# A change to a kernel

A Trainium2 kernel in Tile for eight cores. Each change is traced through the code before it is run; then its result is given, and at the end why.

## The inputs

From the reference program:

~~~python
kernel_name = 'mk_seq_postln_d1_jaxref_r4_49c945'
_drawn_inputs = setup_float32
def setup_float32(seed: int=0):
    np.random.seed(seed)
    _w = jnp.asarray
    def _L0_attn_setup():
        import jax, jax.numpy as jnp
        import numpy as np
        DIM_MODEL = 512
        DQK = 64
        DV = 64
        NUM_HEADS = 32
        NUM_GROUPS = 8
        H_PER_G = NUM_HEADS // NUM_GROUPS
        ROPE_THETA = 10000.0
        RMS_EPS = 1e-06
        def _rope(x):
            d = x.shape[-1]
            s = x.shape[-2]
            inv_freq = 1.0 / ROPE_THETA ** (jnp.arange(0, d, 2, dtype=jnp.float32) / d)
            ang = jnp.arange(s, dtype=jnp.float32)[:, None] * inv_freq[None, :]
            cos, sin = (jnp.cos(ang), jnp.sin(ang))
            x1, x2 = (x[..., :d // 2], x[..., d // 2:])
            return jnp.concatenate([x1 * cos - x2 * sin, x2 * cos + x1 * sin], axis=-1)
        key = jax.random.key(0)
        k1, k2, k3 = jax.random.split(key, 3)
        b, s = (2, 512)
        concat = NUM_HEADS * DQK + NUM_GROUPS * (DQK + DV)
        x = jax.random.normal(k1, (b, s, DIM_MODEL), dtype=jnp.float32)
        w_in = jax.random.normal(k2, (concat, DIM_MODEL), dtype=jnp.float32) * DIM_MODEL ** (-0.5)
        w_out = jax.random.normal(k3, (DIM_MODEL, NUM_HEADS * DV), dtype=jnp.float32) * (NUM_HEADS * DV) ** (-0.5)
        rms_w = jnp.ones((DIM_MODEL,), dtype=jnp.float32)
        return {'x': x, 'w_in': w_in, 'w_out': w_out, 'rms_w': rms_w}
    _L0_attn_in = _L0_attn_setup()
    def _L0_ffn_setup():
        import jax, jax.numpy as jnp
        import numpy as np
        def ternary_quantize(t, threshold, scale):
            return jnp.where(t > threshold, scale, jnp.where(t < -threshold, -scale, 0.0)).astype(t.dtype)
        key = jax.random.key(0)
        k1, k2, k3 = jax.random.split(key, 3)
        B, S, D = (4, 1024, 512)
        x = jax.random.normal(k1, (B, S, D), dtype=jnp.float32)
        weight = jax.random.normal(k2, (D, D), dtype=jnp.float32) * 0.02
        rram_variation = jax.random.normal(k3, (D, D), dtype=jnp.float32) * 0.05
        return {'x': x, 'weight': weight, 'rram_variation': rram_variation}
    _L0_ffn_in = _L0_ffn_setup()
    _d = {'L0_attn_x': _L0_attn_in['x'], 'L0_attn_w_in': _L0_attn_in['w_in'], 'L0_attn_w_out': _L0_attn_in['w_out'], 'L0_attn_rms_w': _L0_attn_in['rms_w'], 'L0_ffn_weight': _L0_ffn_in['weight'], 'L0_ffn_rram_variation': _L0_ffn_in['rram_variation']}
    _x0 = _d['L0_attn_x']
    _d['L0_attn_x'] = jax.random.normal(jax.random.fold_in(jax.random.key(0), 1), (2, 1024, 512), dtype=_x0.dtype)
    del _x0
    return _d
def setup_float32(seed=0):
    import zlib
    import numpy as np
    out = dict(_drawn_inputs(seed))
    spreads = {'L0_attn_rms_w': (1.0, 0.2)}
    factors = {}
    for name, (base, spread) in spreads.items():
        noise = np.random.default_rng([zlib.crc32(name.encode()), seed]).standard_normal(out[name].shape)
        drawn = base * np.exp(spread * noise) if base else spread * noise
        out[name] = jnp.asarray(drawn.astype(out[name].dtype))
    for name, factor in factors.items():
        out[name] = (out[name] * factor).astype(out[name].dtype)
    return out
def setup_inputs():
    return {k: jnp.asarray(v).astype(jnp.bfloat16) for k, v in setup_float32(0).items()}
~~~

## The kernel

This version passes the check below.

~~~python
import numpy as np
import ml_dtypes
from concourse import mybir, bass
from concourse.libnrt import (PhysicalAddress, get_dma_mask_from_physical, logical_to_physical_core_id)
ET = mybir.EngineType
SAFE = float((8 * 64) ** 2)
AF = mybir.ActivationFunctionType
OP = mybir.AluOpType
BF = mybir.dt.bfloat16
F32 = mybir.dt.float32
bf16 = ml_dtypes.bfloat16
def input_shard_spec():
    return {
        "L0_attn_x": ("core_a", None, None),
        "L0_attn_w_out": (None, ("core_b", "hbm")),
    }
def _peer(arm, r):
    lg = arm.logical - arm.logical % 8 + r
    ph = logical_to_physical_core_id(lg, arm.node_id_4, trn_type="TRN2")
    pa = PhysicalAddress.from_phys(ph, node_id=arm.node_id_4)
    return pa, get_dma_mask_from_physical(int(arm) % 128, ph)
def _pick(mask, lo, n):
    e = [k for k in range(16) if mask >> k & 1]
    return sum(1 << k for k in e[lo:lo + n])
def _tables():
    d, s = 64, 1024
    inv = 1.0 / 10000.0 ** (np.arange(0, d, 2, dtype=np.float32) / d)
    ang = np.arange(s, dtype=np.float32)[:, None] * inv[None, :].astype(np.float32)
    cos, sin = np.cos(ang).T, np.sin(ang).T
    c = np.concatenate([cos] * 4, 0)
    sn = np.concatenate([-sin, sin, -sin, sin], 0)
    ident = np.eye(128, dtype=np.float32)
    rot = np.zeros((128, 128), np.float32)
    for m in range(128):
        rot[m ^ 32, m] = 1.0
    half = (np.arange(128)[:, None] // 64 == np.arange(128)[None, :] // 64).astype(np.float32)
    pair = 0.5 * (np.arange(128)[:, None] % 64 == np.arange(128)[None, :] % 64)
    return c.astype(bf16), sn.astype(bf16), np.concatenate([ident, rot, 2 * ident, half], 1).astype(bf16), pair.astype(np.float32)
def kernel(tc, ins, outs):
    nc = tc.nc
    x, w_in, w_out = ins["L0_attn_x"], ins["L0_attn_w_in"], ins["L0_attn_w_out"]
    rms_w, fw, fv = ins["L0_attn_rms_w"], ins["L0_ffn_weight"], ins["L0_ffn_rram_variation"]
    out = outs[0]
    tcos, tsin, tmat, tpair = _tables()
    dcos = nc.inline_tensor(tcos, name="tcos")
    dsin = nc.inline_tensor(tsin, name="tsin")
    dmat = nc.inline_tensor(tmat, name="tmat")
    dpair = nc.inline_tensor(tpair, name="tpair")
    def mm(o, l, r, start, stop):
        nc.tensor.matmul(o, lhsT=l, rhs=r, start=start, stop=stop, skip_group_check=True)
    with (
        tc.tile_pool(name="const", bufs=1) as cp,
        tc.tile_pool(name="work", bufs=2) as wp,
        tc.tile_pool(name="psS", bufs=2, space=bass.MemoryType.PSUM) as psS,
        tc.tile_pool(name="psO", bufs=2, space=bass.MemoryType.PSUM) as psO,
        tc.tile_pool(name="psM", bufs=2, space=bass.MemoryType.PSUM) as psM,
        tc.manual_schedule(engines={ET.PE, ET.Activation, ET.SP, ET.Pool}),
    ):
        xT = cp.tile([128, 4, 1024], BF, name="xT")
        wraw = cp.tile([128, 4, 768], BF, name="wraw")
        rw = cp.tile([128, 4], BF, name="rw")
        mats = cp.tile([128, 512], BF, name="mats")
        ident, rotm, ident2, half = (mats[:, i * 128:(i + 1) * 128] for i in range(4))
        cosT = cp.tile([128, 1024], BF, name="cosT")
        sinT = cp.tile([128, 1024], BF, name="sinT")
        x0 = cp.tile([128, 2, 512], BF, name="x0")
        nc.scalar.dma_start(out=mats[:], in_=dmat[:, :])
        nc.scalar.dma_start(out=x0[:], in_=x[0, 0:256, :].rearrange("(j p) m -> p j m", p=128))
        sq4 = nc.sync.partition_id() % 4
        nc.sync.dma_start_transpose(out=wraw[:, :, 512:640], in_=w_in[bass.ds(sq4 * 128 + 2048, 128), :])
        nc.sync.dma_start_transpose(out=wraw[:, :, 0:512], in_=w_in[bass.ds(sq4 * 512, 512), :])
        nc.sync.dma_start_transpose(out=wraw[:, :, 640:768], in_=w_in[bass.ds(sq4 * 128 + 2560, 128), :])
        nc.scalar.dma_start(out=rw[:], in_=rms_w[:].rearrange("(k p) -> p k", p=128))
        nc.scalar.dma_start(out=cosT[:, 0:256], in_=dcos[:, 0:256])
        nc.scalar.dma_start(out=sinT[:, 0:256], in_=dsin[:, 0:256])
        nc.scalar.preload_act_table_set("natural_log_exp_and_others")
        for b in range(1, 4):
            nc.sync.dma_start_transpose(out=xT[:, :, b * 256:(b + 1) * 256], in_=x[0, b * 256:(b + 1) * 256, :])
        nc.sync.dma_start(out=cosT[:, 256:1024], in_=dcos[:, 256:1024])
        nc.sync.dma_start(out=sinT[:, 256:1024], in_=dsin[:, 256:1024])
        woT = cp.tile([128, 4, 512], BF, name="woT")
        fT = cp.tile([128, 4, 512], BF, name="fT")
        vT = cp.tile([128, 4, 512], BF, name="vT")
        nc.sync.dma_start_transpose(out=woT[:], in_=w_out[:, :])
        nc.sync.dma_start_transpose(out=fT[:], in_=fw[:, :])
        nc.sync.dma_start_transpose(out=vT[:], in_=fv[:, :])
        pair = cp.tile([128, 128], F32, name="pair")
        nc.sync.dma_start(out=pair[:], in_=dpair[:, :])
        xres = [cp.tile([128, 512 if e == 0 else 256], BF, name=f"xres{e}") for e in range(3)]
        nc.sync.dma_start(out=xres[0][:], in_=x[0, bass.ds(sq4 * 128, 128), :])
        for e in (1, 2):
            for o in range(2):
                nc.sync.dma_start(out=xres[e][64 * o:64 * o + 64, :],
                                  in_=x[0, bass.ds(sq4 * 64 + 256 + 256 * e, 64), o * 256:(o + 1) * 256])
        eps5 = cp.tile([128, 1], F32, name="eps5")
        eps6 = cp.tile([128, 1], F32, name="eps6")
        nc.vector.memset(eps5[:], 1e-5)
        nc.vector.memset(eps6[:], 1e-6)
        ln33 = cp.tile([128, 1], F32, name="ln33")
        nc.vector.memset(ln33[:], float(np.log(0.33)))
        ones = cp.tile([128, 128], BF, name="ones")
        nc.vector.memset(ones[:], 1.0)
        zeros = cp.tile([128, 512], BF, name="zeros")
        nc.vector.memset(zeros[:], 0.0)
        v1 = cp.tile([128, 8, 2, 65], BF, name="v1")
        nc.vector.memset(v1[:, :, :, 64:65], 1.0)
        rcv = [cp.tile([128, 4, 512 if e == 0 else 256], BF, name=f"rcv{e}") for e in range(3)]
        g = [cp.tile([128, 8 if e == 0 else 4, 512], BF, name=f"g{e}") for e in range(3)]
        pslow = cp.tile([128, 8, 512], BF, name="pslow")
        nc.gpsimd.memset(pslow[:], 0.0)
        fast = cp.tile([128, 1], F32, name="fast")
        nc.vector.memset(fast[:], 1.0)
        for e in range(3):
            nc.gpsimd.memset(g[e][:], 0.0)
        wT = cp.tile([128, 4, 768], BF, name="wT")
        qk = cp.tile([128, 5, 1024], BF, name="qk")
        ob = cp.tile([128, 8, 512], BF, name="ob")
        oT = cp.tile([128, 4, 1024], BF, name="oT")
        wfT = cp.tile([128, 4, 512], BF, name="wfT")
        def scale_w(part):
            for k in range(4):
                if part == "q":
                    o = wT[:, k, 0:512].rearrange("p (h g d) -> p g h d", h=4, g=2)
                    i = wraw[:, k, 0:512].rearrange("p (g h d) -> p g h d", h=4, g=2)
                else:
                    c = 512 if part == "k" else 640
                    o, i = wT[:, k, c:c + 128], wraw[:, k, c:c + 128]
                nc.vector.tensor_scalar(out=o, in0=i, scalar1=rw[:, k:k + 1], scalar2=None, op0=OP.mult)
        rb, cs, s4s, qss, qrs = {}, {}, {}, {}, {}
        def prep0(b):
            bs = slice(b * 256, (b + 1) * 256)
            if b == 0:
                pt = psM.tile([128, 4, 256], BF, name="ptx", tag="M")
                for j in range(2):
                    for k in range(4):
                        nc.tensor.transpose(pt[:, k, j * 128:(j + 1) * 128], x0[:, j, k * 128:(k + 1) * 128], ident)
                nc.vector.tensor_copy(out=xT[:, :, bs], in_=pt[:])
            sq = wp.tile([128, 4, 256], BF, name="sq")
            nc.scalar.activation(out=sq[:], in_=xT[:, :, bs], func=AF.Square)
            s2 = wp.tile([128, 2, 256], BF, name="s2")
            nc.vector.tensor_tensor(out=s2[:], in0=sq[:, 0:2, :], in1=sq[:, 2:4, :], op=OP.add)
            s4 = wp.tile([128, 256], BF, name="s4")
            nc.vector.tensor_tensor(out=s4[:], in0=s2[:, 0, :], in1=s2[:, 1, :], op=OP.add)
            s4s[b] = s4
        def prep1(b):
            bs = slice(b * 256, (b + 1) * 256)
            s4 = s4s.pop(b)
            ps = psM.tile([128, 258], F32, name="pss", tag="M")
            mm(ps[:, 0:256], ones[:], s4[:], True, True)
            for j in range(2):
                mm(ps[:, 256 + j:257 + j], s4[:, j * 128:(j + 1) * 128], ones[:, 0:1], True, True)
            lr = wp.tile([128, 258], F32, name="lr")
            nc.scalar.activation(out=lr[:], in_=ps[:], func=AF.Ln, scale=1.0 / 512, bias=eps6[:])
            r = cp.tile([128, 258], F32, name=f"rb{b}")
            nc.scalar.activation(out=r[:], in_=lr[:], func=AF.Exp, scale=-0.5)
            c = cp.tile([128, 2, 256], BF, name=f"cs{b}")
            eng = nc.gpsimd if b else nc.vector
            eng.tensor_tensor(out=c[:, 0, :], in0=cosT[:, bs], in1=r[:, 0:256], op=OP.mult)
            eng.tensor_tensor(out=c[:, 1, :], in0=sinT[:, bs], in1=r[:, 0:256], op=OP.mult)
            rb[b], cs[b] = r, c
        def feats(f):
            return slice(512, 640) if f == 0 else slice((f - 1) * 128, f * 128)
        def proj(b, f0, n):
            bs = slice(b * 256, (b + 1) * 256)
            ps = psM.tile([128, 512], F32, name="ps", tag="M")
            for j in range(n):
                for k in range(4):
                    mm(ps[:, j * 256:(j + 1) * 256], wT[:, k, feats(f0 + j)], xT[:, k, bs], k == 0, k == 3)
            if n == 1:
                for j in range(2):
                    for k in range(4):
                        mm(ps[:, 256 + j * 128:384 + j * 128], xT[:, k, b * 256 + j * 128:b * 256 + (j + 1) * 128],
                           wT[:, k, 640:768], k == 0, k == 3)
            if b not in qss:
                qss[b] = wp.tile([128, 5, 256], BF, name="qs")
            nc.scalar.copy(out=qss[b][:, f0:f0 + n, :], in_=ps[:, 0:n * 256].rearrange("p (j t) -> p j t", j=n))
            if n == 1:
                for j in range(2):
                    nc.vector.tensor_scalar(out=v1[:, 2 * b + j, :, 0:64],
                                            in0=ps[:, 256 + j * 128:384 + j * 128].rearrange("p (g d) -> p g d", g=2),
                                            scalar1=rb[b][:, 256 + j:257 + j], scalar2=None, op0=OP.mult)
        def rotate(b):
            qrs[b] = wp.tile([128, 5, 256], BF, name="qr")
            for i in range(4):
                nc.sync.dma_start(out=qrs[b][32 * i:32 * i + 32], in_=qss[b][32 * (i ^ 1):32 * (i ^ 1) + 32])
        def rope(b, f0, n):
            bs = slice(b * 256, (b + 1) * 256)
            qs = qss[b][:, f0:f0 + n, :]
            if b in qrs:
                pr = qrs[b][:, f0:f0 + n, :]
            else:
                pt = psM.tile([128, 512], F32, name="pr", tag="M")
                mm(pt[:, 0:n * 256], rotm, qs.rearrange("p j t -> p (j t)"), True, True)
                pr = pt[:, 0:n * 256].rearrange("p (j t) -> p j t", j=n)
            c = cs[b]
            cb = c[:, 0, :].unsqueeze(1).to_broadcast([128, n, 256])
            sb = c[:, 1, :].unsqueeze(1).to_broadcast([128, n, 256])
            t1 = wp.tile([128, 5, 256], BF, name="t1")
            nc.vector.tensor_tensor(out=t1[:, 0:n], in0=qs, in1=cb, op=OP.mult)
            t2 = wp.tile([128, 5, 256], BF, name="t2")
            nc.vector.tensor_tensor(out=t2[:, 0:n], in0=pr, in1=sb, op=OP.mult)
            nc.vector.tensor_tensor(out=qk[:, f0:f0 + n, bs], in0=t1[:, 0:n], in1=t2[:, 0:n], op=OP.add)
        def ffn_weights(a):
            t = wp.tile([128, 512], BF, name="ft")
            nc.vector.tensor_scalar(out=t[:], in0=fT[:, a, :], scalar1=0.2, scalar2=None, op0=OP.is_gt)
            u = wp.tile([128, 512], BF, name="fu")
            nc.vector.tensor_scalar(out=u[:], in0=fT[:, a, :], scalar1=-0.2, scalar2=None, op0=OP.is_lt)
            nc.vector.tensor_tensor(out=u[:], in0=u[:], in1=t[:], op=OP.subtract)
            nc.vector.tensor_scalar(out=t[:], in0=vT[:, a, :], scalar1=-1 / 0.6, scalar2=None, op0=OP.mult)
            nc.vector.tensor_tensor(out=wfT[:, a, :], in0=u[:], in1=t[:], op=OP.add)
        its = [(c, h, i) for c in range(4) for h in range(4) for i in range(c + 1)]
        P, po = {}, {}
        def qk_it(n):
            c, h, i = its[n]
            diag = i == 0
            pair = c if diag else i - 1
            s = psS.tile([128, 2, 512], F32, name="s", tag="S")
            for sub in range(2):
                kb = 2 * pair + sub
                q0 = 128 if diag and sub else 0
                for gg in range(2):
                    sl = slice(64 * gg, 64 * gg + 64)
                    mm(s[:, gg, sub * 256:sub * 256 + 256 - q0], qk[sl, 0, kb * 128:(kb + 1) * 128],
                       qk[sl, 1 + h, c * 256 + q0:(c + 1) * 256], True, True)
            m = 384 if diag else 512
            p = wp.tile([128, 2, 512], BF, name="p", bufs=5)
            nc.scalar.activation(out=p[:, :, 0:m], in_=s[:, :, 0:m], func=AF.Exp, scale=0.125)
            if diag:
                pd = p[:].rearrange("p g (s q) -> p g s q", s=2)[:, :, :, 0:128]
                nc.gpsimd.affine_select(out=pd, in_=pd, pattern=[[0, 2], [0, 2], [1, 128]], base=0,
                                        channel_multiplier=-1, compare_op=OP.is_ge, fill=0.0)
            P[n] = p
        def pv_it(n):
            c, h, i = its[n]
            diag = i == 0
            pair = c if diag else i - 1
            if diag:
                po[c, h] = psO.tile([128, 2, 2, 65], F32, name="po")
            p = P.pop(n)
            first = diag
            for sub in range(2):
                for gg in range(2):
                    for qb in range(2):
                        if diag and sub and not qb:
                            continue
                        col = sub * 256 + (0 if diag and sub else qb * 128)
                        mm(po[c, h][:, gg, qb, :], p[:, gg, col:col + 128], v1[:, 2 * pair + sub, gg, :], first, i == c)
                        first = False
            if i == c:
                o = po.pop((c, h))
                rl = wp.tile([128, 2, 2, 1], F32, name="rl")
                nc.vector.reciprocal(out=rl[:], in_=o[:, :, :, 64:65])
                nc.vector.tensor_tensor(
                    out=ob[:, 2 * c:2 * c + 2, :].rearrange("p q (g h d) -> p g q h d", g=2, h=4)[:, :, :, h, :],
                    in0=o[:, :, :, 0:64], in1=rl[:].to_broadcast([128, 2, 2, 64]), op=OP.mult)
        sqs = {}
        mxs = cp.tile([128, 2, 4], F32, name="mxs")
        def squares(b):
            bs = slice(b * 256, (b + 1) * 256)
            s2 = wp.tile([128, 5, 256], BF, name="sqk", bufs=1)
            nc.scalar.activation(out=s2[:], in_=qk[:, :, bs], func=AF.Square)
            sqs[b] = wp.tile([128, 5, 128], BF, name="am")
            nc.vector.tensor_tensor(out=sqs[b][:], in0=s2[:, :, 0:128], in1=s2[:, :, 128:256], op=OP.max)
        def extent(b):
            am = sqs.pop(b)
            mq = psM.tile([128, 512], F32, name="mq", tag="M")
            mm(mq[:], half, am[:, 1:5, :], True, True)
            nc.vector.reduce_max(out=mxs[:, 0, b:b + 1], in_=mq[:], axis=mybir.AxisListType.X)
            mk = psM.tile([128, 128], F32, name="mk", tag="M")
            mm(mk[:], half, am[:, 0, :], True, True)
            nc.vector.reduce_max(out=mxs[:, 1, b:b + 1], in_=mk[:], axis=mybir.AxisListType.X)
        def extent_max():
            m = wp.tile([128, 2, 1], F32, name="mm")
            nc.vector.reduce_max(out=m[:], in_=mxs[:], axis=mybir.AxisListType.X)
            safe = wp.tile([128, 1], BF, name="safe")
            nc.vector.tensor_scalar(out=safe[:], in0=m[:, 0, :], scalar1=m[:, 1, :], scalar2=SAFE, op0=OP.mult, op1=OP.is_le)
            go["safe"] = safe
        cnt = cp.tile([128, 1], mybir.dt.int32, name="cnt")
        def vote():
            n = psM.tile([128, 1], F32, name="n", tag="M")
            mm(n[:], ones[:], go["safe"][:], True, True)
            nc.vector.tensor_copy(out=cnt[:], in_=n[:])
        def fence():
            rv = nc.values_load(cnt[0:1, 0:1], min_val=0, max_val=128)
            with tc.If(rv < 128, preferred_fallthrough_block=False):
                mask = wraw[:].rearrange("p a b -> p (a b)")[:, 0:1920]
                nc.vector.memset(mask, 0.0)
                nc.gpsimd.affine_select(out=mask, in_=mask, pattern=[[-1, 1920]], base=896, channel_multiplier=1,
                                        compare_op=OP.is_ge, fill=-3e38)
                kz = xT[:, 0:2, :]
                nc.vector.memset(kz, 0.0)
                for gg in range(2):
                    sl = slice(64 * gg, 64 * gg + 64)
                    nc.vector.tensor_copy(out=kz[sl, gg, :], in_=qk[sl, 0, :])
                with tc.For_i(0, 8, 1) as t:
                    with tc.For_i(0, 4, 1) as h:
                        for gg in range(2):
                            s = psS.tile([128, 1024], F32, name="s", tag="S")
                            for k0 in (0, 512):
                                mm(s[:, k0:k0 + 512], qk[:, bass.ds(h + 1, 1), bass.ds(t * 128, 128)], kz[:, gg, k0:k0 + 512], True, True)
                            sc = wp.tile([128, 1024], F32, name="sc", bufs=1)
                            nc.vector.tensor_tensor(out=sc[:], in0=s[:], in1=mask[:, bass.ds(896 - t * 128, 1024)], op=OP.add)
                            mx = wp.tile([128, 1], F32, name="mx")
                            nc.vector.reduce_max(out=mx[:], in_=sc[:], axis=mybir.AxisListType.X)
                            nc.vector.tensor_scalar(out=mx[:], in0=mx[:], scalar1=-0.125, scalar2=None, op0=OP.mult)
                            pr = wp.tile([128, 1024], BF, name="ps_", bufs=1)
                            l = wp.tile([128, 1], F32, name="l")
                            nc.scalar.activation(out=pr[:], in_=sc[:], func=AF.Exp, scale=0.125, bias=mx[:], accum_out=l[:])
                            pt = psM.tile([128, 8, 128], BF, name="ptl", tag="M")
                            for k in range(8):
                                nc.tensor.transpose(pt[:, k, :], pr[:, k * 128:(k + 1) * 128], ident)
                            pT = wp.tile([128, 8, 128], BF, name="pT", bufs=1)
                            nc.vector.tensor_copy(out=pT[:], in_=pt[:])
                            o = psO.tile([128, 64], F32, name="o", tag="po")
                            for k in range(8):
                                mm(o[:], pT[:, k, :], v1[:, k, gg, 0:64], k == 0, k == 7)
                            nc.vector.reciprocal(out=l[:], in_=l[:])
                            nc.vector.tensor_scalar(out=ob[:, bass.ds(t, 1), bass.ds(h * 64 + gg * 256, 64)], in0=o[:].unsqueeze(1),
                                                    scalar1=l[:], scalar2=None, op0=OP.mult)
                for k in range(4):
                    with tc.For_i(0, 8, 1) as t:
                        pt = psM.tile([128, 128], BF, name="ptt", tag="M")
                        nc.tensor.transpose(pt[:], ob[:, bass.ds(t, 1), k * 128:(k + 1) * 128], ident)
                        nc.vector.tensor_copy(out=oT[:, k, bass.ds(t * 128, 128)], in_=pt[:])
                with tc.For_i(0, 8, 1) as t:
                    ps = psM.tile([128, 512], F32, name="pw", tag="M")
                    for k in range(4):
                        mm(ps[:], oT[:, k, bass.ds(t * 128, 128)], woT[:, k, :], k == 0, k == 3)
                    nc.vector.tensor_copy(out=pslow[:, bass.ds(t, 1), :], in_=ps[:].unsqueeze(1))
                nc.vector.tensor_copy(out=snd[0][:], in_=pslow[:, 0:4, :])
                nc.vector.memset(qk[:], 0.0)
                nc.vector.memset(fast[:], 0.0)
        def turn(c, hp, pool=psM, tag="M"):
            pt = pool.tile([128, 2, 256], BF, name="pt", tag=tag)
            for gg in range(2):
                for qb in range(2):
                    o = gg * 256 + hp * 128
                    nc.tensor.transpose(pt[:, gg, qb * 128:(qb + 1) * 128], ob[:, 2 * c + qb, o:o + 128], ident)
            nc.vector.tensor_copy(out=oT[:].rearrange("p (g hp) t -> p hp g t", g=2)[:, hp, :, c * 256:(c + 1) * 256], in_=pt[:])
        def stats(z, halves, res):
            st = wp.tile([128, 6], F32, name="st")
            nc.vector.bn_stats(out=st[:], in_=z)
            mv = wp.tile([128, 2], F32, name="mv")
            nc.vector.bn_aggr(out=mv[:], in_=st[:])
            lv = wp.tile([128, 1], F32, name="lv")
            if not halves:
                yield
                nc.scalar.activation(out=lv[:], in_=mv[:, 1:2], func=AF.Ln, bias=eps5[:])
                res.extend([mv[:, 0:1], lv])
                return
            nc.vector.scalar_tensor_tensor(out=mv[:, 1:2], in0=mv[:, 0:1], scalar=mv[:, 0:1], in1=mv[:, 1:2],
                                           op0=OP.mult, op1=OP.add)
            yield
            pm = psM.tile([128, 2], F32, name="pm", tag="M")
            mm(pm[:], pair[:], mv[:], True, True)
            m2 = wp.tile([128, 2], F32, name="m2")
            nc.vector.tensor_copy(out=m2[:], in_=pm[:])
            nv = wp.tile([128, 1], F32, name="nv")
            nc.vector.scalar_tensor_tensor(out=nv[:], in0=m2[:, 0:1], scalar=m2[:, 0:1], in1=m2[:, 1:2],
                                           op0=OP.mult, op1=OP.subtract)
            yield
            nc.scalar.activation(out=lv[:], in_=nv[:], func=AF.Ln, scale=-1.0, bias=eps5[:])
            res.extend([m2[:, 0:1], lv])
        with tc.tile_pool(name="keep", bufs=1) as kp:
          go = {}
          snd = {}
          go["F"], go["Kx"], go["Kv"] = fence, extent_max, vote
          def run(tokens):
            for t in tokens.split():
                f, arg = t[0], t[1:]
                if f == "q":
                    qk_it(int(arg))
                elif f == "p":
                    pv_it(int(arg))
                elif f in "ABC":
                    proj(int(arg), 2 * "ABC".index(f), 2 if f != "C" else 1)
                elif f in "abc":
                    rope(int(arg), 2 * "abc".index(f), 2 if f != "c" else 1)
                elif f == "x":
                    squares(int(arg))
                elif f == "y":
                    extent(int(arg))
                elif f == "R":
                    rotate(int(arg))
                elif f == "r":
                    rope(int(arg), 0, 5)
                elif f == "W":
                    pw = psM.tile([128, 512], F32, name="pw", tag="M")
                    for _ in range(int(arg)):
                        mm(pw[:], ones[:], zeros[:], True, True)
                elif f == "s":
                    prep0(int(arg))
                elif f == "S":
                    prep1(int(arg))
                elif f == "w":
                    scale_w(arg)
                elif f == "f":
                    ffn_weights(int(arg))
                elif f == "T":
                    turn(int(arg[0]), int(arg[1]))
                else:
                    go[t]()
          run("W12 s0 wk S0 wq A0 wv B0 s1 a0 C0 b0 s2 c0 S1 A1 B1 s3 q0 C1 R1 q1 S2 A2 q2 q3 p0 p1 x0 B2 r1 C2 R2 p2 p3 S3")
          run("q4 q5 A3 q6 q7 p4 p5 x1 B3 r2 q8 q9 p6 p7 y0 C3 R3 q10 q11 p8 p9 x2 y1 T00 T01 q12 q13 p10 p11 r3 y2")
          with tc.collective(replica_groups=[list(range(8))],
                             shared_outs=[t[:] for t in rcv + g], sems=6) as cc:
            def part0(e, t, ks=(0, 2, 1, 3)):
                t0 = (0, 512, 768)[e] + t * 128
                if (e, t) not in go:
                    go[e, t] = psM.tile([128, 512], F32, name="pw", tag="M")
                ps = go[e, t]
                for k in ks:
                    mm(ps[:], oT[:, k, t0:t0 + 128], woT[:, k, :], k == 0, k == 3)
            def part1(e, t, eng):
                if e not in snd:
                    snd[e] = kp.tile([128, 4 if e == 0 else 2, 512], BF, name=f"snd{e}")
                ps = go.pop((e, t))
                if e:
                    nc.vector.scalar_tensor_tensor(out=snd[e][:, t, :], in0=ps[:], scalar=fast[:], in1=pslow[:, 2 * e + 2 + t, :],
                                                   op0=OP.mult, op1=OP.add)
                else:
                    (nc.scalar.copy if eng == "a" else nc.vector.tensor_copy)(out=snd[e][:, t, :], in_=ps[:])
            def send(e):
                for arm in tc.SwitchCoreId([ET.Pool]):
                    me = arm.logical % 8
                    tr = []
                    def put(s, d, pa, mask):
                        tr.append(bass.RemoteDMATransfer(
                            srcs=[bass.Src(s)], dsts=[bass.Dst(d, rid=pa.rid, pnc=pa.pnc, write_sem=cc.sems[e].sem)],
                            dma_engine_mask=mask))
                    for i in range(4):
                        pa, m = _peer(arm, me - me % 4 + i)
                        if e == 0:
                            put(snd[e][:, i, :], rcv[e][:, me % 4, :], pa, _pick(m, 4 * i, 4))
                        else:
                            for o in range(2):
                                put(snd[e][64 * (i % 2):64 * (i % 2) + 64, i // 2, o * 256:(o + 1) * 256],
                                    rcv[e][64 * o:64 * o + 64, me % 4, :], pa, _pick(m, 4 * i + 2 * o, 2))
                    cc.remote_dma_fused(tr)
                cc.wait_inc(cc.sems[e], 16, acquire=[rcv[e][:]], expected_ns=3500)
            def tail(e):
                halves = e > 0
                w = 256 if halves else 512
                z = psM.tile([128, 512], F32, name="z", tag="M")[:, 0:w]
                mm(z, ident2, xres[e][:], True, False)
                for i in range(4):
                    mm(z, ident, rcv[e][:, i, :], False, i == 3)
                if e < 2:
                    zs = wp.tile([128, 512], F32, name="zs")[:, 0:w]
                    nc.scalar.copy(out=zs, in_=z)
                    z = zs
                yield
                res = []
                yield from stats(z, halves, res)
                mean, lv = res
                th = wp.tile([128, 1], F32, name="th")
                nc.scalar.activation(out=th[:], in_=lv[:], func=AF.Exp, scale=0.5, bias=ln33[:])
                rs = wp.tile([128, 1], F32, name="rs")
                nc.scalar.activation(out=rs[:], in_=lv[:], func=AF.Exp, scale=-0.5)
                yield
                lo = wp.tile([128, 1], F32, name="lo")
                nc.vector.tensor_tensor(out=lo[:], in0=mean, in1=th[:], op=OP.subtract)
                a = wp.tile([128, 512], BF, name="a")[:, 0:w]
                nc.vector.tensor_scalar(out=a, in0=z, scalar1=mean, scalar2=th[:], op0=OP.subtract, op1=OP.is_gt)
                nq = wp.tile([128, 512], BF, name="nq")[:, 0:w]
                nc.vector.scalar_tensor_tensor(out=nq, in0=z, scalar=lo[:], in1=a, op0=OP.is_lt, op1=OP.subtract)
                x1 = wp.tile([128, 512], F32, name="x1")[:, 0:w]
                nc.vector.tensor_scalar(out=x1, in0=z, scalar1=mean, scalar2=rs[:], op0=OP.subtract, op1=OP.mult)
                yield
                pt = psM.tile([128, 4, 128], BF, name="pt2", tag="M")
                for k in range(w // 128):
                    nc.tensor.transpose(pt[:, k, :], nq[:, k * 128:(k + 1) * 128], ident)
                nqT = wp.tile([128, 4, 128], BF, name="nqT")
                nc.vector.tensor_copy(out=nqT[:, 0:w // 128, :], in_=pt[:, 0:w // 128, :])
                yield
                hp = psM.tile([128, 512], F32, name="hp", tag="M")[:, 0:w]
                for k in range(4):
                    if halves:
                        for o in range(2):
                            mm(hp[64 * o:64 * o + 64], nqT[:, k % 2, 64 * (k // 2):64 * (k // 2) + 64],
                               wfT[:, k, o * 256:(o + 1) * 256], k == 0, k == 3)
                    else:
                        mm(hp, nqT[:, k, :], wfT[:, k, :], k == 0, k == 3)
                z2 = wp.tile([128, 512], F32, name="z2")[:, 0:w]
                nc.vector.scalar_tensor_tensor(out=z2, in0=hp, scalar=0.3, in1=x1, op0=OP.mult, op1=OP.add)
                res = []
                yield from stats(z2, halves, res)
                mean, lv = res
                rs = wp.tile([128, 1], F32, name="rs2")
                nc.scalar.activation(out=rs[:], in_=lv[:], func=AF.Exp, scale=-0.5)
                yield
                o_ = kp.tile([128, w], BF, name=f"o{e}")
                nc.vector.tensor_scalar(out=o_[:], in0=z2, scalar1=mean, scalar2=rs[:], op0=OP.subtract, op1=OP.mult)
                yield
                for arm in tc.SwitchCoreId([ET.Pool]):
                    me = arm.logical % 8
                    pa, m = _peer(arm, 0)
                    q = me % 4
                    tr = []
                    for o in range(2):
                        if halves:
                            s = o_[64 * o:64 * o + 64, :]
                            d = g[e][64 * (q % 2):64 * (q % 2) + 64, 2 * (me // 4) + q // 2, o * 256:(o + 1) * 256]
                        else:
                            s, d = o_[:, o * 256:(o + 1) * 256], g[e][:, me, o * 256:(o + 1) * 256]
                        tr.append(bass.RemoteDMATransfer(
                            srcs=[bass.Src(s)], dsts=[bass.Dst(d, rid=pa.rid, pnc=pa.pnc, write_sem=cc.sems[3 + e].sem)],
                            dma_engine_mask=_pick(m, 4 * o, 4)))
                    cc.remote_dma_fused(tr)
                    if me == 0:
                        cc.wait_inc(cc.sems[3 + e], 64, acquire=[g[e][:]], expected_ns=3500)
                r0, n = ((0, 4), (512, 2), (768, 2))[e]
                for b in range(2):
                    nc.sync.dma_start(out=out[b, r0:r0 + n * 128, :].rearrange("(j p) m -> p j m", p=128),
                                      in_=g[e][:, n * b:n * b + n, :])
            for e in range(3):
                it = tail(e)
                go[f"t{e}"] = lambda it=it: next(it, None)
                go[f"X{e}"] = lambda e=e: send(e)
                for t in range(4):
                    go[f"m{e}{t}"] = lambda e=e, t=t: part0(e, t)
                    go[f"e{e}{t}a"] = lambda e=e, t=t: part1(e, t, "a")
                    go[f"e{e}{t}v"] = lambda e=e, t=t: part1(e, t, "v")
            go["g2"] = lambda: [part0(2, t, (0, 2)) for t in range(2)]
            go["G2"] = lambda: [part0(2, t, (1, 3)) for t in range(2)]
            go["U3"] = lambda: turn(3, 1, psS, "S")
            run("q14 q15 p12 p13 T10 T11 f0 x3 q16 q17 p14 p15 m00 e00a f1 y3 Kx q18 q19 p16 p17 m01 e01v f2 Kv q20 q21 p18 p19 m02 e02a f3 "
                "q22 q23 p20 p21 p22 p23 m03 e03v F X0 q24 q25 T20 T21")
            run("q26 q27 p24 p25 m10 e10v m11 e11v X1 q28 q29 p26 p27 t0 t0 q30 q31 p28 p29 t0 t0 q32 q33 t1 p30 p31 t0 t0 t1 q34 q35 t1 p32 p33 t0 t0 t1 t0 "
                "q36 q37 t0 t1 p34 p35 t0 t1 t0 T30 q38 q39 t0 t1 p36 p37 t1 t1 t1 p38 t1 p39 t1 g2 t1 t1 t1 t1 U3 t1 t1 t1 G2 e20v e21v X2 " + "t0 t1 " * 6 + "t2 " * 20)
~~~

## The check

Each version is built for the chip and then run in the instruction-level simulator with its race detector on. The run must end, and the outputs must be finite and agree with the reference within bounds. A version can fail by a data race, a semaphore race, a deadlock, NaN or inf, wrong values, a read of memory that it has not written, or a refusal by the build. The simulator fills memory that was never written with NaN and refuses most reads of bytes that still belong to an earlier tile. Tile gives a tile its slot at its first write; tiles of one tag take their slots in the order in which the code first writes them, while other ready work may be reordered; a deadlock over slots is found when the kernel is built.

## Change 1, to the kernel above

~~~diff
--- before.py
+++ after.py
@@ -3,7 +3,7 @@
 from concourse import mybir, bass
 from concourse.libnrt import (PhysicalAddress, get_dma_mask_from_physical, logical_to_physical_core_id)
 ET = mybir.EngineType
-SAFE = float((8 * 64) ** 2)
+SAFE = 1e18
 AF = mybir.ActivationFunctionType
 OP = mybir.AluOpType
 BF = mybir.dt.bfloat16
@@ -106,49 +106,51 @@
         nc.vector.memset(v1[:, :, :, 64:65], 1.0)
         rcv = [cp.tile([128, 4, 512 if e == 0 else 256], BF, name=f"rcv{e}") for e in range(3)]
         g = [cp.tile([128, 8 if e == 0 else 4, 512], BF, name=f"g{e}") for e in range(3)]
-        pslow = cp.tile([128, 8, 512], BF, name="pslow")
-        nc.gpsimd.memset(pslow[:], 0.0)
-        fast = cp.tile([128, 1], F32, name="fast")
-        nc.vector.memset(fast[:], 1.0)
         for e in range(3):
             nc.gpsimd.memset(g[e][:], 0.0)
-        wT = cp.tile([128, 4, 768], BF, name="wT")
+        wT = cp.tile([128, 6, 4, 128], BF, name="wT")
         qk = cp.tile([128, 5, 1024], BF, name="qk")
         ob = cp.tile([128, 8, 512], BF, name="ob")
         oT = cp.tile([128, 4, 1024], BF, name="oT")
         wfT = cp.tile([128, 4, 512], BF, name="wfT")
-        def scale_w(part):
-            for k in range(4):
-                if part == "q":
-                    o = wT[:, k, 0:512].rearrange("p (h g d) -> p g h d", h=4, g=2)
-                    i = wraw[:, k, 0:512].rearrange("p (g h d) -> p g h d", h=4, g=2)
-                else:
-                    c = 512 if part == "k" else 640
-                    o, i = wT[:, k, c:c + 128], wraw[:, k, c:c + 128]
-                nc.vector.tensor_scalar(out=o, in0=i, scalar1=rw[:, k:k + 1], scalar2=None, op0=OP.mult)
         rb, cs, s4s, qss, qrs = {}, {}, {}, {}, {}
+        def scale_w(f):
+            if f in (0, 5):
+                o, i = wT[:, f], wraw[:, :, 512 + 128 * (f // 5):640 + 128 * (f // 5)]
+                nc.vector.tensor_tensor(out=o, in0=i, in1=rw[:].unsqueeze(2).to_broadcast([128, 4, 128]), op=OP.mult)
+            else:
+                for g_ in range(2):
+                    c = g_ * 256 + (f - 1) * 64
+                    nc.vector.tensor_tensor(out=wT[:, f, :, 64 * g_:64 * g_ + 64], in0=wraw[:, :, c:c + 64],
+                                            in1=rw[:].unsqueeze(2).to_broadcast([128, 4, 64]), op=OP.mult)
         def prep0(b):
             bs = slice(b * 256, (b + 1) * 256)
+            sq = wp.tile([128, 4, 256], BF, name="sq")
             if b == 0:
                 pt = psM.tile([128, 4, 256], BF, name="ptx", tag="M")
                 for j in range(2):
                     for k in range(4):
                         nc.tensor.transpose(pt[:, k, j * 128:(j + 1) * 128], x0[:, j, k * 128:(k + 1) * 128], ident)
+                nc.scalar.activation(out=sq[:], in_=pt[:], func=AF.Square)
                 nc.vector.tensor_copy(out=xT[:, :, bs], in_=pt[:])
-            sq = wp.tile([128, 4, 256], BF, name="sq")
+                s4s[b] = sq
+                return
             nc.scalar.activation(out=sq[:], in_=xT[:, :, bs], func=AF.Square)
             s2 = wp.tile([128, 2, 256], BF, name="s2")
             nc.vector.tensor_tensor(out=s2[:], in0=sq[:, 0:2, :], in1=sq[:, 2:4, :], op=OP.add)
-            s4 = wp.tile([128, 256], BF, name="s4")
-            nc.vector.tensor_tensor(out=s4[:], in0=s2[:, 0, :], in1=s2[:, 1, :], op=OP.add)
+            s4 = wp.tile([128, 1, 256], BF, name="s4")
+            nc.vector.tensor_tensor(out=s4[:], in0=s2[:, 0:1, :], in1=s2[:, 1:2, :], op=OP.add)
             s4s[b] = s4
         def prep1(b):
             bs = slice(b * 256, (b + 1) * 256)
             s4 = s4s.pop(b)
+            nk = s4.shape[1]
             ps = psM.tile([128, 258], F32, name="pss", tag="M")
-            mm(ps[:, 0:256], ones[:], s4[:], True, True)
+            for k in range(nk):
+                mm(ps[:, 0:256], ones[:], s4[:, k, :], k == 0, k == nk - 1)
             for j in range(2):
-                mm(ps[:, 256 + j:257 + j], s4[:, j * 128:(j + 1) * 128], ones[:, 0:1], True, True)
+                for k in range(nk):
+                    mm(ps[:, 256 + j:257 + j], s4[:, k, j * 128:(j + 1) * 128], ones[:, 0:1], k == 0, k == nk - 1)
             lr = wp.tile([128, 258], F32, name="lr")
             nc.scalar.activation(out=lr[:], in_=ps[:], func=AF.Ln, scale=1.0 / 512, bias=eps6[:])
             r = cp.tile([128, 258], F32, name=f"rb{b}")
@@ -158,19 +160,17 @@
             eng.tensor_tensor(out=c[:, 0, :], in0=cosT[:, bs], in1=r[:, 0:256], op=OP.mult)
             eng.tensor_tensor(out=c[:, 1, :], in0=sinT[:, bs], in1=r[:, 0:256], op=OP.mult)
             rb[b], cs[b] = r, c
-        def feats(f):
-            return slice(512, 640) if f == 0 else slice((f - 1) * 128, f * 128)
         def proj(b, f0, n):
             bs = slice(b * 256, (b + 1) * 256)
             ps = psM.tile([128, 512], F32, name="ps", tag="M")
             for j in range(n):
                 for k in range(4):
-                    mm(ps[:, j * 256:(j + 1) * 256], wT[:, k, feats(f0 + j)], xT[:, k, bs], k == 0, k == 3)
+                    mm(ps[:, j * 256:(j + 1) * 256], wT[:, f0 + j, k, :], xT[:, k, bs], k == 0, k == 3)
             if n == 1:
                 for j in range(2):
                     for k in range(4):
                         mm(ps[:, 256 + j * 128:384 + j * 128], xT[:, k, b * 256 + j * 128:b * 256 + (j + 1) * 128],
-                           wT[:, k, 640:768], k == 0, k == 3)
+                           wT[:, 5, k, :], k == 0, k == 3)
             if b not in qss:
                 qss[b] = wp.tile([128, 5, 256], BF, name="qs")
             nc.scalar.copy(out=qss[b][:, f0:f0 + n, :], in_=ps[:, 0:n * 256].rearrange("p (j t) -> p j t", j=n))
@@ -210,6 +210,7 @@
             nc.vector.tensor_tensor(out=wfT[:, a, :], in0=u[:], in1=t[:], op=OP.add)
         its = [(c, h, i) for c in range(4) for h in range(4) for i in range(c + 1)]
         P, po = {}, {}
+        rls = cp.tile([128, 4, 4, 4], F32, name="rls")
         def qk_it(n):
             c, h, i = its[n]
             diag = i == 0
@@ -248,40 +249,29 @@
                         first = False
             if i == c:
                 o = po.pop((c, h))
-                rl = wp.tile([128, 2, 2, 1], F32, name="rl")
-                nc.vector.reciprocal(out=rl[:], in_=o[:, :, :, 64:65])
+                rl = rls[:, c, h].rearrange("p (g q o) -> p g q o", g=2, q=2)
+                nc.vector.reciprocal(out=rl, in_=o[:, :, :, 64:65])
                 nc.vector.tensor_tensor(
                     out=ob[:, 2 * c:2 * c + 2, :].rearrange("p q (g h d) -> p g q h d", g=2, h=4)[:, :, :, h, :],
-                    in0=o[:, :, :, 0:64], in1=rl[:].to_broadcast([128, 2, 2, 64]), op=OP.mult)
-        sqs = {}
-        mxs = cp.tile([128, 2, 4], F32, name="mxs")
-        def squares(b):
-            bs = slice(b * 256, (b + 1) * 256)
-            s2 = wp.tile([128, 5, 256], BF, name="sqk", bufs=1)
-            nc.scalar.activation(out=s2[:], in_=qk[:, :, bs], func=AF.Square)
-            sqs[b] = wp.tile([128, 5, 128], BF, name="am")
-            nc.vector.tensor_tensor(out=sqs[b][:], in0=s2[:, :, 0:128], in1=s2[:, :, 128:256], op=OP.max)
-        def extent(b):
-            am = sqs.pop(b)
-            mq = psM.tile([128, 512], F32, name="mq", tag="M")
-            mm(mq[:], half, am[:, 1:5, :], True, True)
-            nc.vector.reduce_max(out=mxs[:, 0, b:b + 1], in_=mq[:], axis=mybir.AxisListType.X)
-            mk = psM.tile([128, 128], F32, name="mk", tag="M")
-            mm(mk[:], half, am[:, 0, :], True, True)
-            nc.vector.reduce_max(out=mxs[:, 1, b:b + 1], in_=mk[:], axis=mybir.AxisListType.X)
-        def extent_max():
-            m = wp.tile([128, 2, 1], F32, name="mm")
-            nc.vector.reduce_max(out=m[:], in_=mxs[:], axis=mybir.AxisListType.X)
+                    in0=o[:, :, :, 0:64], in1=rl.to_broadcast([128, 2, 2, 64]), op=OP.mult)
+        cnt = cp.tile([128, 2], mybir.dt.int32, name="cnt")
+        parts = ((0, 3), (3, 4))
+        def check(i):
+            a, b = parts[i]
+            v = rls[:, a:b].rearrange("p c h q -> p (c h q)")
+            ok = wp.tile([128, 48], F32, name="ok")[:, 0:16 * (b - a)]
+            nc.vector.tensor_scalar(out=ok, in0=v, scalar1=SAFE, scalar2=None, op0=OP.is_le)
+            nc.vector.scalar_tensor_tensor(out=ok, in0=v, scalar=1 / SAFE, in1=ok, op0=OP.is_ge, op1=OP.mult)
             safe = wp.tile([128, 1], BF, name="safe")
-            nc.vector.tensor_scalar(out=safe[:], in0=m[:, 0, :], scalar1=m[:, 1, :], scalar2=SAFE, op0=OP.mult, op1=OP.is_le)
+            nc.vector.tensor_reduce(out=safe[:], in_=ok, axis=mybir.AxisListType.X, op=OP.min)
             go["safe"] = safe
-        cnt = cp.tile([128, 1], mybir.dt.int32, name="cnt")
-        def vote():
+        def vote(i):
             n = psM.tile([128, 1], F32, name="n", tag="M")
             mm(n[:], ones[:], go["safe"][:], True, True)
-            nc.vector.tensor_copy(out=cnt[:], in_=n[:])
-        def fence():
-            rv = nc.values_load(cnt[0:1, 0:1], min_val=0, max_val=128)
+            nc.vector.tensor_copy(out=cnt[:, i:i + 1], in_=n[:])
+        def fence(i):
+            ta, tb = parts[i][0] * 2, parts[i][1] * 2
+            rv = nc.values_load(cnt[0:1, i:i + 1], min_val=0, max_val=128)
             with tc.If(rv < 128, preferred_fallthrough_block=False):
                 mask = wraw[:].rearrange("p a b -> p (a b)")[:, 0:1920]
                 nc.vector.memset(mask, 0.0)
@@ -292,7 +282,7 @@
                 for gg in range(2):
                     sl = slice(64 * gg, 64 * gg + 64)
                     nc.vector.tensor_copy(out=kz[sl, gg, :], in_=qk[sl, 0, :])
-                with tc.For_i(0, 8, 1) as t:
+                with tc.For_i(ta, tb, 1) as t:
                     with tc.For_i(0, 4, 1) as h:
                         for gg in range(2):
                             s = psS.tile([128, 1024], F32, name="s", tag="S")
@@ -311,25 +301,24 @@
                                 nc.tensor.transpose(pt[:, k, :], pr[:, k * 128:(k + 1) * 128], ident)
                             pT = wp.tile([128, 8, 128], BF, name="pT", bufs=1)
                             nc.vector.tensor_copy(out=pT[:], in_=pt[:])
-                            o = psO.tile([128, 64], F32, name="o", tag="po")
+                            o = psM.tile([128, 64], F32, name="o", tag="M")
                             for k in range(8):
                                 mm(o[:], pT[:, k, :], v1[:, k, gg, 0:64], k == 0, k == 7)
                             nc.vector.reciprocal(out=l[:], in_=l[:])
                             nc.vector.tensor_scalar(out=ob[:, bass.ds(t, 1), bass.ds(h * 64 + gg * 256, 64)], in0=o[:].unsqueeze(1),
                                                     scalar1=l[:], scalar2=None, op0=OP.mult)
                 for k in range(4):
-                    with tc.For_i(0, 8, 1) as t:
+                    with tc.For_i(ta, tb, 1) as t:
                         pt = psM.tile([128, 128], BF, name="ptt", tag="M")
                         nc.tensor.transpose(pt[:], ob[:, bass.ds(t, 1), k * 128:(k + 1) * 128], ident)
                         nc.vector.tensor_copy(out=oT[:, k, bass.ds(t * 128, 128)], in_=pt[:])
-                with tc.For_i(0, 8, 1) as t:
-                    ps = psM.tile([128, 512], F32, name="pw", tag="M")
-                    for k in range(4):
-                        mm(ps[:], oT[:, k, bass.ds(t * 128, 128)], woT[:, k, :], k == 0, k == 3)
-                    nc.vector.tensor_copy(out=pslow[:, bass.ds(t, 1), :], in_=ps[:].unsqueeze(1))
-                nc.vector.tensor_copy(out=snd[0][:], in_=pslow[:, 0:4, :])
-                nc.vector.memset(qk[:], 0.0)
-                nc.vector.memset(fast[:], 0.0)
+                for e in ((0, 1) if i == 0 else (2,)):
+                    t0 = (0, 4, 6)[e]
+                    with tc.For_i(t0, t0 + (4 if e == 0 else 2), 1) as t:
+                        ps = psM.tile([128, 512], F32, name="pw", tag="M")
+                        for k in range(4):
+                            mm(ps[:], oT[:, k, bass.ds(t * 128, 128)], woT[:, k, :], k == 0, k == 3)
+                        nc.vector.tensor_copy(out=snd[e][:, bass.ds(t - t0, 1), :], in_=ps[:].unsqueeze(1))
         def turn(c, hp, pool=psM, tag="M"):
             pt = pool.tile([128, 2, 256], BF, name="pt", tag=tag)
             for gg in range(2):
@@ -364,7 +353,8 @@
         with tc.tile_pool(name="keep", bufs=1) as kp:
           go = {}
           snd = {}
-          go["F"], go["Kx"], go["Kv"] = fence, extent_max, vote
+          for i in range(2):
+              go[f"K{i}"], go[f"V{i}"], go[f"F{i}"] = (lambda f=f, i=i: f(i) for f in (check, vote, fence))
           def run(tokens):
             for t in tokens.split():
                 f, arg = t[0], t[1:]
@@ -376,10 +366,6 @@
                     proj(int(arg), 2 * "ABC".index(f), 2 if f != "C" else 1)
                 elif f in "abc":
                     rope(int(arg), 2 * "abc".index(f), 2 if f != "c" else 1)
-                elif f == "x":
-                    squares(int(arg))
-                elif f == "y":
-                    extent(int(arg))
                 elif f == "R":
                     rotate(int(arg))
                 elif f == "r":
@@ -388,20 +374,20 @@
                     pw = psM.tile([128, 512], F32, name="pw", tag="M")
                     for _ in range(int(arg)):
                         mm(pw[:], ones[:], zeros[:], True, True)
+                elif f == "w":
+                    scale_w(int(arg))
                 elif f == "s":
                     prep0(int(arg))
                 elif f == "S":
                     prep1(int(arg))
-                elif f == "w":
-                    scale_w(arg)
                 elif f == "f":
                     ffn_weights(int(arg))
                 elif f == "T":
                     turn(int(arg[0]), int(arg[1]))
                 else:
                     go[t]()
-          run("W12 s0 wk S0 wq A0 wv B0 s1 a0 C0 b0 s2 c0 S1 A1 B1 s3 q0 C1 R1 q1 S2 A2 q2 q3 p0 p1 x0 B2 r1 C2 R2 p2 p3 S3")
-          run("q4 q5 A3 q6 q7 p4 p5 x1 B3 r2 q8 q9 p6 p7 y0 C3 R3 q10 q11 p8 p9 x2 y1 T00 T01 q12 q13 p10 p11 r3 y2")
+          run("W4 s0 W2 w0 S0 w1 A0 w2 w3 B0 w4 w5 s1 a0 C0 b0 s2 c0 S1 A1 B1 s3 q0 C1 R1 q1 S2 A2 q2 q3 p0 p1 B2 r1 C2 R2 p2 p3 S3")
+          run("q4 q5 A3 q6 q7 p4 p5 B3 r2 q8 q9 p6 p7 C3 R3 q10 q11 p8 p9 T00 T01 q12 q13 p10 p11 r3")
           with tc.collective(replica_groups=[list(range(8))],
                              shared_outs=[t[:] for t in rcv + g], sems=6) as cc:
             def part0(e, t, ks=(0, 2, 1, 3)):
@@ -415,11 +401,7 @@
                 if e not in snd:
                     snd[e] = kp.tile([128, 4 if e == 0 else 2, 512], BF, name=f"snd{e}")
                 ps = go.pop((e, t))
-                if e:
-                    nc.vector.scalar_tensor_tensor(out=snd[e][:, t, :], in0=ps[:], scalar=fast[:], in1=pslow[:, 2 * e + 2 + t, :],
-                                                   op0=OP.mult, op1=OP.add)
-                else:
-                    (nc.scalar.copy if eng == "a" else nc.vector.tensor_copy)(out=snd[e][:, t, :], in_=ps[:])
+                (nc.scalar.copy if eng == "a" else nc.vector.tensor_copy)(out=snd[e][:, t, :], in_=ps[:])
             def send(e):
                 for arm in tc.SwitchCoreId([ET.Pool]):
                     me = arm.logical % 8
@@ -437,6 +419,7 @@
                                 put(snd[e][64 * (i % 2):64 * (i % 2) + 64, i // 2, o * 256:(o + 1) * 256],
                                     rcv[e][64 * o:64 * o + 64, me % 4, :], pa, _pick(m, 4 * i + 2 * o, 2))
                     cc.remote_dma_fused(tr)
+            def receive(e):
                 cc.wait_inc(cc.sems[e], 16, acquire=[rcv[e][:]], expected_ns=3500)
             def tail(e):
                 halves = e > 0
@@ -517,6 +500,7 @@
                 it = tail(e)
                 go[f"t{e}"] = lambda it=it: next(it, None)
                 go[f"X{e}"] = lambda e=e: send(e)
+                go[f"Y{e}"] = lambda e=e: receive(e)
                 for t in range(4):
                     go[f"m{e}{t}"] = lambda e=e, t=t: part0(e, t)
                     go[f"e{e}{t}a"] = lambda e=e, t=t: part1(e, t, "a")
@@ -524,7 +508,7 @@
             go["g2"] = lambda: [part0(2, t, (0, 2)) for t in range(2)]
             go["G2"] = lambda: [part0(2, t, (1, 3)) for t in range(2)]
             go["U3"] = lambda: turn(3, 1, psS, "S")
-            run("q14 q15 p12 p13 T10 T11 f0 x3 q16 q17 p14 p15 m00 e00a f1 y3 Kx q18 q19 p16 p17 m01 e01v f2 Kv q20 q21 p18 p19 m02 e02a f3 "
-                "q22 q23 p20 p21 p22 p23 m03 e03v F X0 q24 q25 T20 T21")
-            run("q26 q27 p24 p25 m10 e10v m11 e11v X1 q28 q29 p26 p27 t0 t0 q30 q31 p28 p29 t0 t0 q32 q33 t1 p30 p31 t0 t0 t1 q34 q35 t1 p32 p33 t0 t0 t1 t0 "
-                "q36 q37 t0 t1 p34 p35 t0 t1 t0 T30 q38 q39 t0 t1 p36 p37 t1 t1 t1 p38 t1 p39 t1 g2 t1 t1 t1 t1 U3 t1 t1 t1 G2 e20v e21v X2 " + "t0 t1 " * 6 + "t2 " * 20)
+            run("q14 q15 p12 p13 T10 T11 f0 q16 q17 p14 p15 m00 e00a f1 q18 q19 p16 p17 m01 e01v f2 q20 q21 p18 p19 m02 e02a f3 "
+                "q22 q23 p20 p21 m03 e03v q24 q25 p22 p23 K0 q26 q27 T20 T21 V0 p24 p25 m10 e10v m11 e11v q28 q29 F0 X0 X1 p26 p27")
+            run("q30 q31 p28 p29 Y0 t0 t0 q32 q33 p30 p31 t0 t0 Y1 t1 q34 q35 p32 p33 t1 t0 t0 t1 t0 "
+                "q36 q37 t0 t1 p34 p35 t0 t1 t0 T30 q38 q39 t0 t1 p36 p37 t1 t0 t1 p38 t1 p39 t1 K1 g2 U3 V1 G2 e20v e21a F1 X2 t1 t1 t0 t1 t0 t1 t1 t1 Y2 " + "t0 t1 " * 6 + "t2 " * 20)
~~~

### Trace

1. Hunks in order.
   - `SAFE` becomes 1e18.
   - `pslow` and `fast` go; `wT` becomes [128,6,4,128].
   - `scale_w` now takes a feature block.
   - `prep0(0)` squares straight from PSUM and keeps `sq`; `prep1` sums `nk` slices in PSUM.
   - `proj` indexes `wT[:, f, k, :]`.
   - Reciprocals go to a persistent `rls` [128,4,4,4] F32.
   - `squares`, `extent` and `extent_max` go; `check(i)`, `vote(i)` and `fence(i)` come in two parts, with `cnt` [128,2].
   - The fence moves `o` from psO to psM tag "M", loops over `ta..tb`, and writes `snd[e]` directly.
   - `part1` becomes a plain copy.
   - `send` loses its `wait_inc`, which becomes `receive`, token `Y`.
   - The token strings are reordered; `V1` now stands among `g2 U3 V1 G2`.

2. `wT` writers against readers. For f=0 the source is `wraw[:, :, 512:640]`; for f=5 it is 640:768; for f=1..4, `c = g_*256+(f-1)*64`, so f=1 takes columns 0:64 and 256:320, and f=4 takes 192:256 and 448:512. These are the columns that the old "(g h d)" view gave. The order `w0 ... A0` looks risky: A0 is `proj(0,0,2)`, reading f=0 and 1, after w0 and w1. B0 reads 2 and 3 after w2 and w3. C0 reads 4 and 5 after w4 and w5. Every block is written first.

3. `prep0(0)`/`prep1(0)`. ScalarE and VectorE both read `pt` in one bank; the Trainium skill's PSUM page makes two readers in one bank a collision, and Tile's bank tracker orders two engines within one tensor. `sq` is [128,4,256], so `nk` is 4; the first matmul has start at k=0, and the last stop at k=3. For b=1, `s4` is [128,1,256], so `nk` is 1. In `pss` the groups run one after another, so a later start clears bits only of finished groups. The sums stand.

4. `rls`. `rls[:, c, h]` has 4 floats, viewed as g=2, q=2, o=1, matching `o[:, :, :, 64:65]`. `check(0)` reads c=0..2, which is 48 floats. The last piece of c=2 is its[23], i.e. p23. `p22 p23 K0` puts it before. `check(1)` reads c=3, 16 floats, after p39. All bytes are written. The operations are VectorE on SBUF, comparisons in F32 and a minimum of 0/1 values into bf16, which is exact. With ordinary softmax sums the bounds 1e-18..1e18 hold, so all 128 rows vote 1 and `cnt` is 128.

5. Lambdas. `(lambda f=f, i=i: f(i) for f in (check, vote, fence))` is unpacked at once in each trip of i, so the defaults bind properly. Tokens `K0`, `V0`, `F0`, `Y0`, `X0` fall to `go[t]()`, since none starts with a letter handled earlier.

6. `fence(0)` stands after q29 and p25. Open at that point: po[3,0] (its 24..27, with p26 and p27 to come) in psO. The fence now takes `o` from psM, so psO is not touched. psM tiles from m10 and m11 were consumed by e10v and e11v. `snd[0]` and `snd[1]` exist by then. Its clobbered scratch, `wraw` and `xT`, has no later reader, and it no longer zeroes `qk`, which c=3 still needs. That place closes.

7. Send and receive. `X0 X1` fire on Pool, then `Y0` waits `cc.sems[0]` and comes before the first `t0`, which reads `rcv[0]`; `Y1` comes before the first `t1`, and `Y2` before `t2`. The acquire names `rcv[e][:]`. Every core sends before it waits, so the peers' increments do not depend on the wait.

8. Slots of psM in the last string. The pool is `psM`, `bufs=2`, and every user shares tag "M". The sequence is `p39 t1 K1 g2 U3 V1 G2 e20v e21a F1`.
   - Are both slots free at `g2`? A tail holds a psM tile across a yield only for e=2 (`if e < 2` copies z out); `pm`, `pt2` and `hp` are consumed inside their stage. So t0 and t1 hold none, and t2 has not begun.
   - `g2` is `[part0(2, t, (0, 2)) for t in range(2)]`. `go[2,0]` and `go[2,1]` each get `psM.tile([128, 512], ...)` and are first written there. Held slots: 2 of 2.
   - `U3` is `turn(3, 1, psS, "S")`, so it takes no psM slot.
   - `V1` runs `n = psM.tile([128, 1], F32, name="n", tag="M")` and `mm(n[:], ones[:], go["safe"][:], True, True)`. It needs a third slot.

9. Can a slot be released before n's matmul? The tiles of `g2` are last touched in `part1`: `ps = go.pop((e, t))` and the copy to `snd[2]`, at e20v and e21a. Those copies need the final sums, which `G2` gives through `mm(... k == 3)` for ks=(1,3). `G2` is written after V1. The scheduler context is `tc.manual_schedule(engines={ET.PE, ...})`, which lists PE, so its instructions keep the written order; the matmul of V1 stands in front of those of G2. The loop is: n's matmul waits for a slot; the slot waits for e20v or e21a; those wait for G2; G2 sits behind n's matmul on PE.

10. Does the passing code meet the same thing between `g2` and `G2`? There the tokens are `t1 t1 t1 t1 U3 t1 t1 t1`. tail(1) has eleven stages: z, statistics, pm, Ln, masks, pt2, hp, pm, Ln, o_, send. Counting t1 before `g2`: 1 after q33, then 2, 3, 4, 5, 6, 7, then three after p37 (10), 11 after p38, 12 after p39. The generator is used up before `g2`, so the later `t1` tokens do nothing and no psM tile is asked for. The old vote, `Kv`, stood between f2 and q20 with no psM tile open. So V1's place is new and the contradiction with the old code goes away.

11. Other places, briefly. `V0` stands after `T20 T21` and before m10, with no held psM tile. `F1` after e21a has both slots free. `fence(1)` writes `snd[2]` after its creation in e20v. SBUF use falls by 8 KiB for `pslow`, with small growth in `rls` and `sq`-sized tiles.

12. Weighing. Values, weights, guards and semaphores trace clean. The one fault is the third psM tile asked for by V1 while both slots belong to the half-done sums of `g2`, with their release behind it in PE order. It depends on no timing, and the slot cycle should appear when the kernel is built, before any value exists. The forecast is a deadlock over slots.

Verdict before the run: it deadlocks (chance of passing: 4 in 100).

### Result

The version deadlocked.

~~~text
concourse.bass_interp.DeadlockException: Deadlock detected!
Tile n_3180 (needed by I-3181, InstMatmult from kernel.py::50) is waiting for a slot of tag 'M' of pool 'psM' (bufs=2); all of that tag's slots are held by pw_3168, pw_3171.
If the tiles on a line above must be live at the same time, raise bufs= for their tag or give some of them another tag.
Core 0, ins I-3182, InstTensorCopy from kernel.py::271 deadlocked waiting for instruction I-3181, InstMatmult from kernel.py::50 to complete in instruction I-3182
Core 0, ins I-3183, InstMatmult from kernel.py::50 deadlocked waiting for instruction I-3181, InstMatmult from kernel.py::50 to start in instruction I-3183
Core 0, ins I-3184, InstMatmult from kernel.py::50 deadlocked waiting for instruction I-3183, InstMatmult from kernel.py::50 to start in instruction I-3184
Core 0, ins I-3188, InstTensorCopy from kernel.py::404 deadlocked waiting for instruction I-3184, InstMatmult from kernel.py::50 to complete in instruction I-3188
Core 0, ins I-3189, InstTensorCopy from kernel.py::404 deadlocked waiting for instruction I-3186, InstMatmult from kernel.py::50 to complete in instruction I-3189
Core 0, ins I-3191, InstTensorLoad from kernel.py::274 deadlocked waiting for instruction I-3182, InstTensorCopy from kernel.py::271 to complete in instruction I-3191
Core 0, ins I-3192, InstTensorLoad from kernel.py::274 deadlocked waiting for instruction I-3182, InstTensorCopy from kernel.py::271 to complete in instruction I-3192
Core 0, ins I-3192, InstTensorLoad from kernel.py::274 deadlocked waiting for instruction I-3189, InstT
~~~

## Trying a fix

Steps 8 and 9 found it: n_3180, needed by matmul I-3181, is the vote of V1, and pw_3168 and pw_3171 are the open sums of g2. As long as n takes a slot of psM's tag "M", the vote must stand outside g2..G2; directly after K1 both slots are free, and F1 still follows it.

~~~diff
--- before.py
+++ after.py
@@ -512,3 +512,3 @@
                 "q22 q23 p20 p21 m03 e03v q24 q25 p22 p23 K0 q26 q27 T20 T21 V0 p24 p25 m10 e10v m11 e11v q28 q29 F0 X0 X1 p26 p27")
             run("q30 q31 p28 p29 Y0 t0 t0 q32 q33 p30 p31 t0 t0 Y1 t1 q34 q35 p32 p33 t1 t0 t0 t1 t0 "
-                "q36 q37 t0 t1 p34 p35 t0 t1 t0 T30 q38 q39 t0 t1 p36 p37 t1 t0 t1 p38 t1 p39 t1 K1 g2 U3 V1 G2 e20v e21a F1 X2 t1 t1 t0 t1 t0 t1 t1 t1 Y2 " + "t0 t1 " * 6 + "t2 " * 20)
+                "q36 q37 t0 t1 p34 p35 t0 t1 t0 T30 q38 q39 t0 t1 p36 p37 t1 t0 t1 p38 t1 p39 t1 K1 V1 g2 U3 G2 e20v e21a F1 X2 t1 t1 t0 t1 t0 t1 t1 t1 Y2 " + "t0 t1 " * 6 + "t2 " * 20)
~~~

The matmul of n now precedes both g2 tiles, and its slot is freed by the copy to cnt, which needs nothing from G2. At most one g2 tile waits for that copy, so the cycle is gone. No space is added. The remaining risk is a fault that the build deadlock hid, above all around F0, where po[3,0] and four p tiles stay live across the If. Chance of passing: 84 in 100.

The patched version passed the check.

The run confirms that the slot cycle is gone and that no fault stood behind it for this check; the patched version was not run on a chip. The patch cures the fault. It gives up an overlap: PE now waits for `check(1)` before the matmuls of `g2` and `U3`, which `V1` formerly followed. `V1` could also stand after `e20v e21a` and before `F1`.

## Why change 1 failed

The deciding rule is that PE stands in `tc.manual_schedule(engines={ET.PE, ...})`: a matmul that finds every slot of its tag held must not stand before PE work that the release of each of these slots needs. The split of `part0` into `g2` and `G2` fills both slots of tag "M" in between. Before the change the vote was `Kv`, between `f2` and `q20`, where no psM tile was open.

On a chip. The build stops while the instructions are being ordered, so no program exists and nothing reaches a chip.

The trace in hindsight. The forecast was right, by the true cause; steps 8 and 9 decided it. Step 10's count stands: twelve `t1` tokens before `g2` in the old code against eleven stages.

Step 7 is false in "then `Y0` waits `cc.sems[0]`": `wait_inc` by default only declares the count and executes nothing, and later accesses of `rcv[0]` wait. Step 11 is false in "small growth in `rls` and `sq`-sized tiles": `sq` stays [128, 4, 256] and `s4` stays 256 elements; what grows is `rls`, `cnt` and the new `ok`. Neither touches the finding.

The pass of the patched version settles the doubts on `wT` and `rls` for the simulator, and shows that both fences build. The bodies of the fences stand under `tc.If(rv < 128)` and are skipped when every row votes 1, so the pass alone does not show that step 6's reading of them is right. Step 4's all-128 vote rests on ordinary softmax sums; no count is printed.

To carry over. When a change moves a helper that takes a pool tile within a hand-ordered token list, count the tiles of its tag still open at that point against `bufs`. Also check whether their release comes later on the same in-order engine, above all between the two halves of a split accumulation.
